# A change to a kernel

A Trainium2 kernel in raw Bass. Each change is traced through the code before it is run; then its result is given, and at the end why.

## The inputs

From the reference program:

~~~python
kernel_name = 'mk_rec_standalone_d1_rec_r8_55eb64'
_drawn_inputs = setup_inputs
def setup_inputs(seed: int=0):
    np.random.seed(seed)
    _w = jnp.asarray
    def _rec_inputs():
        import jax
        import jax.numpy as jnp
        _rk = jax.random.key(seed)
        r_x = -0.000849101 + 1.0004 * jax.random.normal(jax.random.fold_in(_rk, 1), (512, 39, 16), jnp.float32)
        return r_x
    r_x = _rec_inputs()
    def _L0_rec_setup():
        import jax, jax.numpy as jnp
        import numpy as np
        LAYER_SIZES = [128, 128, 128]
        F0 = 39
        D = 16
        B = 256
        key = jax.random.key(seed)
        ks = jax.random.split(key, 4)
        field_nums = [F0, LAYER_SIZES[0] // 2, LAYER_SIZES[1] // 2]
        x = jax.random.normal(ks[0], (B, F0, D), dtype=jnp.float32)
        W0 = jax.random.normal(ks[1], (F0 * field_nums[0], LAYER_SIZES[0]), dtype=jnp.float32) * 0.05
        W1 = jax.random.normal(ks[2], (F0 * field_nums[1], LAYER_SIZES[1]), dtype=jnp.float32) * 0.05
        W2 = jax.random.normal(ks[3], (F0 * field_nums[2], LAYER_SIZES[2]), dtype=jnp.float32) * 0.05
        b0 = jnp.zeros((LAYER_SIZES[0],), jnp.float32)
        b1 = jnp.zeros((LAYER_SIZES[1],), jnp.float32)
        b2 = jnp.zeros((LAYER_SIZES[2],), jnp.float32)
        return {'x': x, 'W0': W0, 'W1': W1, 'W2': W2, 'b0': b0, 'b1': b1, 'b2': b2}
    _L0_rec_all = _L0_rec_setup()
    _L0_rec_in = {k: v for k, v in _L0_rec_all.items() if k in ('W0', 'W1', 'W2', 'b0', 'b1', 'b2')}
    del _L0_rec_all
    return {'r_x': r_x, 'L0_rec_W0': _L0_rec_in['W0'], 'L0_rec_W1': _L0_rec_in['W1'], 'L0_rec_W2': _L0_rec_in['W2'], 'L0_rec_b0': _L0_rec_in['b0'], 'L0_rec_b1': _L0_rec_in['b1'], 'L0_rec_b2': _L0_rec_in['b2']}
def setup_inputs(seed=0):
    import zlib
    import numpy as np
    out = dict(_drawn_inputs(seed))
    spreads = {'L0_rec_b0': (0.0, 0.308), 'L0_rec_b1': (0.0, 0.481), 'L0_rec_b2': (0.0, 0.486)}
    factors = {}
    for name, (base, spread) in spreads.items():
        noise = np.random.default_rng([zlib.crc32(name.encode()), seed]).standard_normal(out[name].shape)
        drawn = base * np.exp(spread * noise) if base else spread * noise
        out[name] = jnp.asarray(drawn.astype(out[name].dtype))
    for name, factor in factors.items():
        out[name] = (out[name] * factor).astype(out[name].dtype)
    return out
~~~

## The kernel

This version passes the check below. Lines that stand in the diff are not repeated here, as marked.

~~~python
from contextlib import ExitStack
import concourse.bass as bass
from concourse import mybir
F32 = mybir.dt.float32
F32R = mybir.dt.float32r
ALU = mybir.AluOpType
ACT = mybir.ActivationFunctionType
AX_X = mybir.AxisListType.X
FIELDS = 39
DIM = 16
BATCH = 512
SIZE = 128
HALF = SIZE // 2
COLS = BATCH * DIM
N = 512
BLOCKS = COLS // N
PAIRS = BLOCKS // 2
BB = N // DIM
SHIFTS = FIELDS // 2 + 1
PER = 3
T0 = -(-SHIFTS // PER)
P0 = PER * FIELDS
P0_LAST = (SHIFTS - PER * (T0 - 1)) * FIELDS
# ... lines 24 to 40 stand in the diff
    if layer == 0:
# ... lines 42 to 58 stand in the diff
    with ExitStack() as ctx:
        def sb(name, shape, dt=F32):
            return ctx.enter_context(nc.sbuf_tensor(name, shape, dt))
        def psum(name, shape):
            return ctx.enter_context(nc.psum_tensor(name, shape, F32))
        def sem(name):
            return ctx.enter_context(nc.semaphore(name))
        w0 = sb("w0", [P0, T0, SIZE])
        w_whole = sb("w_whole", [128, N_WHOLE, SIZE])
        w_hi = sb("w_hi", [128, N_SPLIT, SIZE], F32R)
        w_lo = sb("w_lo", [128, N_SPLIT, SIZE], F32R)
# ... lines 70 to 78 stand in the diff
        z_lo = sb("z_lo", [128, LO_RING, G, N], F32R)
        direct = sb("direct", [128, 2, N])
# ... lines 81 to 91 stand in the diff
        w_staged = [None, sem("w1_staged"), sem("w2_staged")]
        w_whole_in = sem("w_whole_in")
        w_hi_made = sem("w_hi_made")
        w_lo_made = sem("w_lo_made")
# ... lines 96 to 130 stand in the diff
        def take(eng, z, hi, lo, layer, g):
            n = len(tiles_of(layer, g))
            rows = P0 if layer == 0 else 128
            if layer and g == G12 - 1:
                under = slice(HALF, 128)
                eng.tensor_tensor(lo[:, 0:n - 1, :], z[:, 0:n - 1, :], hi[:, 0:n - 1, :].bitcast(F32), ALU.subtract)
                return eng.tensor_tensor(hi[under, n - 1, :], z[under, n - 1, :], hi[under, n - 1, :].bitcast(F32),
                                         ALU.subtract)
            return eng.tensor_tensor(lo[0:rows, 0:n, :], z[0:rows, 0:n, :], hi[0:rows, 0:n, :].bitcast(F32),
                                     ALU.subtract)
        block = ctx.enter_context(nc.Block())
        @block.sync
        def _(sp):
            def load_shifted(j):
                for a in range(PER):
                    rows = slice(a * FIELDS, (a + 1) * FIELDS)
                    sp.dma_start(xrep[rows, :], x2[0:FIELDS, bass.ds(N * j, N)]).then_inc(xs_in, 16)
# ... lines 148 to 203 stand in the diff
            sp.dma_start(out[HALF:SIZE, :], sums01[0:HALF, :]).then_inc(out_sent, 16)
            sp.dma_start(out[SIZE:2 * SIZE, 0:done], sums2[:, 0:done]).then_inc(out_sent, 16)
            sp.wait_ge(summed, 2 * BLOCKS)
            sp.dma_start(out[SIZE:2 * SIZE, done:BATCH], sums2[:, done:BATCH]).then_inc(out_sent, 16)
            sp.wait_ge(out_sent, 64)
# ... lines 209 to 235 stand in the diff
                    dst = z_whole[0:rows, slot("W", pair, par, pos, WHOLE_RING), 0:n, :]
                elif kind == "P":
# ... lines 238 to 259 stand in the diff
                nc.vector.tensor_reduce(sums2[:, bass.ds(BB * j, BB)],
# ... lines 261 to 305 stand in the diff
                ready(pool, split_used, number - LO_RING + 1)
                take(nc.gpsimd, z_raw[:, slot("P", pair, par, pos, RAW_RING)],
# ... lines 308 to 355 stand in the diff
                    for t in ts:
                        mm = matmul(w0 if layer == 0 else w_whole, z, t, True, True)
                    mm.then_inc(whole_used, 1)
                    return
                pe.wait_ge(hi_made, before("PV", j, pos) + 1)
                hi = z_hi[:, slot("PV", pair, par, pos, HI_RING)]
                stacked = ts[-1] if layer and last_g else None
                ts = [t for t in ts if t != stacked]
                for t in ts:
                    matmul(w_hi, hi, t, True, False)
                for t in ts:
                    matmul(w_lo, hi, t, False, False)
                pe.wait_ge(lo_made[kind], number + 1)
                lo = z_lo[:, slot("PV", pair, par, pos, LO_RING)]
                for t in ts:
                    mm = matmul(w_hi, lo, t, False, stacked is None)
                if stacked is not None:
                    matmul(w_hi, hi, stacked, False, False)
# ... lines 374 to 397 stand in the diff
                act.wait_ge(made[kind], before(kind, j, pos) + 1)
                ready(act, split_used, before("PV", j, pos) - HI_RING + 1)
# ... lines 400 to 470 stand in the diff
    from concourse.bass_utils import run_bass_kernel_spmd
    x = np.asarray(r_x).transpose(1, 0, 2).reshape(FIELDS, COLS)
    w0 = np.asarray(L0_rec_W0).reshape(FIELDS, FIELDS, SIZE)
    w0a = np.zeros((PER, FIELDS, T0, SIZE), np.float32)
    w0b = np.zeros((PER, FIELDS, T0, SIZE), np.float32)
    f = np.arange(FIELDS)
    for s in range(SHIFTS):
        g = (f + s) % FIELDS
        w0a[s % PER, :, s // PER] = w0[f, g]
        if s:
            w0b[s % PER, :, s // PER] = w0[g, f]
    def tiled(w):
        w = np.concatenate([w, w[-HALF:]])
        return w.reshape(T12, 128, SIZE).transpose(1, 0, 2)
    def some(w, layer, whole):
        return w[:, [t for g, k in enumerate(KINDS[layer]) if (k == "W") == whole for t in tiles_of(layer, g)]]
    def swapped(w):
        return np.concatenate([w[..., HALF:], w[..., :HALF]], axis=-1)
    w1 = tiled(swapped(np.asarray(L0_rec_W1)))
    w2 = tiled(np.asarray(L0_rec_W2))
    arrays = {
        "x2": np.concatenate([x, x]),
        "w0a": w0a.reshape(P0, T0, SIZE),
        "w0b": w0b.reshape(P0, T0, SIZE),
        "w1": some(w1, 1, False),
        "w2": some(w2, 2, False),
        "w_rest": np.concatenate([some(w1, 1, True), some(w2, 2, True)], axis=1),
        "b": np.stack([np.asarray(L0_rec_b0), swapped(np.asarray(L0_rec_b1)), np.asarray(L0_rec_b2)], axis=1),
    }
    arrays = {k: np.ascontiguousarray(v) for k, v in arrays.items()}
    nc = bacc.Bacc("TRN2", target_bir_lowering=False, num_devices=1)
    args = [nc.dram_tensor(k, v.shape, F32, kind="ExternalInput").ap() for k, v in arrays.items()]
    out = nc.dram_tensor("out", (2 * SIZE, BATCH), F32, kind="ExternalOutput").ap()
    cin(nc, *args, out)
    r = run_bass_kernel_spmd(nc, [arrays], core_ids=[0])
    return np.ascontiguousarray(r.results[0]["out"].T)
~~~

## The check

Each version is built for the chip and then run in the instruction-level simulator with its race detector on. The run must end, and the outputs must be finite and agree with the reference within bounds. A version can fail by a data race, a semaphore race, a deadlock, NaN or inf, wrong values, a read of memory that it has not written, or a refusal by the build. The simulator fills memory that was never written with NaN and refuses most reads of bytes that still belong to an earlier tile. The race detector takes semaphore waits and drains, with what follows from them, as order. Queue order serves between TensorE's matmuls and transposes, except in the row-tile case below; on another engine it does not order a compute instruction's write after an earlier compute instruction's read, whatever the distance. It also counts as data races, when nothing orders them, two engines on one PSUM bank and 32-partition quadrant, reads included; two matmuls from different row tiles of one tiling mode into one bank and quadrant; and two Pool instructions in which different Q7 cores both read or both write the same 16 partitions, the cores being counted from each operand's start partition. A wait on an engine's compute instruction covers its earlier compute instructions. Most reads of SBUF or PSUM bytes last written under another tensor's name are refused, padding included.

## Change 1, to the kernel above

~~~diff
--- before.py
+++ after.py
@@ -24,17 +24,36 @@
 T12 = -(-FIELDS // 2)
 G = 2
 TILES = (T0, T12, T12)
-KINDS = ("PWPW", "PVPWPPPWPV", "WPVPPPWPPV")
-STEP = [(l, g, KINDS[l][g]) for l in (1, 0, 2) for g in range(len(KINDS[l]))]
-FIRST_STEP = [e for e in STEP if e[0] == 0]
-LAST_STEP = [e for e in STEP if e[0] != 0]
-WHOLE_RING, RAW_RING, PSUM_RING, HI_RING, LO_RING = 4, 4, 2, 6, 4
-TWICE = 4
-SUMS_AT = (2, 2)
+KINDS = ("PWPW", "PWPWPPVPPV", "PWPPVWPPPV")
+G12 = len(KINDS[1])
+SCHEDULE = "111121021021021021212222"
+WHOLE_RING, RAW_RING, HI_RING, LO_RING = 3, 4, 4, 3
 V_LAG = 2
-RELU2_AT = (1, 4)
-RELU0_AT = (2, 4)
+XREP_AT = 1
+RELU0_AT = 20
+RELU1_AT = 0
+RELU2_AT = 4
+SUM1_AT = 6
+SUM2_AT = 8
 assert KINDS[1][-1] == KINDS[2][-1] == "V"
+def steps():
+    seen, full = [0, 0, 0], []
+    for c in SCHEDULE:
+        layer = int(c)
+        full.append((layer, seen[layer], KINDS[layer][seen[layer]]))
+        seen[layer] += 1
+    assert seen == [len(k) for k in KINDS]
+    return full
+STEP = steps()
+def order(j):
+    if isinstance(j, int):
+        return [e for e in STEP if 0 <= j + (1, 0, -1)[e[0]] < BLOCKS]
+    return STEP
+def before(kinds, j, pos):
+    here = sum(e[2] in kinds for e in order(j)[:pos])
+    if isinstance(j, int):
+        return here + sum(e[2] in kinds for i in range(-1, j) for e in order(i))
+    return before(kinds, 1, 0) + (j - 1) * sum(e[2] in kinds for e in STEP) + here
 def tiles_of(layer, g):
     return range(G * g, min(G * g + G, TILES[layer]))
 def rows_of(layer, t):
@@ -42,17 +61,17 @@
         return P0 if t < T0 - 1 else P0_LAST
     return 128
 def weight_places():
-    place, n = {}, {"split": T0, "whole": 0}
-    for layer, g, kind in STEP:
+    place, n = {}, {"split": 0, "whole": 0}
+    for layer, g, kind in sorted(STEP):
         for t in tiles_of(layer, g):
-            if layer == 0:
-                place[layer, t] = t
-            elif kind != "W":
+            if kind != "W":
                 place[layer, t] = n["split"]
                 n["split"] += 1
-            else:
+            elif layer:
                 place[layer, t] = n["whole"]
                 n["whole"] += 1
+            else:
+                place[layer, t] = t
     return place, n["split"], n["whole"]
 PLACE, N_SPLIT, N_WHOLE = weight_places()
 def cin(nc, x2, w0a, w0b, w1, w2, w_rest, b, out):
@@ -70,9 +89,7 @@
         bias = sb("bias", [128, 3])
         xrep = sb("xrep", [P0, N])
         xshift = sb("xshift", [P0, T0, N])
-        G12 = len(KINDS[1])
-        xwide2 = sb("xwide2", [128, 2, G * TWICE, N])
-        xwide1 = sb("xwide1", [128, T12 - G * TWICE, N])
+        xwide = sb("xwide", [128, 2, T12, N])
         z_whole = sb("z_whole", [128, WHOLE_RING, G, N])
         z_raw = sb("z_raw", [128, RAW_RING, G, N])
         z_hi = sb("z_hi", [128, HI_RING, G, N], F32R)
@@ -81,11 +98,12 @@
         last = sb("last", [128, N])
         sums01 = sb("sums01", [128, BATCH])
         sums2 = sb("sums2", [128, BATCH])
-        acc = psum("acc", [128, 2, N])
+        acc = [psum(f"acc{l}", [128, N]) for l in range(3)]
         h = [psum("h0", [128, N]), psum("h1", [128, N])]
-        z_psum = psum("z_psum", [128, PSUM_RING, G, N])
-        stage = [None, xwide2[:, 1, 0:4, :].rearrange("p a (b s) -> p (a b) s", s=SIZE),
-                 xwide2[:, 1, 4:8, :].rearrange("p a (b s) -> p (a b) s", s=SIZE)]
+        xrep_psum = psum("xrep_psum", [128, N])
+        z_psum = psum("z_psum", [128, G, N])
+        stage = [None, xwide[:, 1, 0:4, :].rearrange("p a (b s) -> p (a b) s", s=SIZE),
+                 xwide[:, 1, 4:8, :].rearrange("p a (b s) -> p (a b) s", s=SIZE)]
         w0t = direct[:].rearrange("p a (b s) -> p (a b) s", s=SIZE)[0:P0, 0:T0, :]
         w0_in = sem("w0_in")
         w0_folded = sem("w0_folded")
@@ -96,35 +114,29 @@
         w1_lo_made = sem("w1_lo_made")
         bias_in = sem("bias_in")
         xs_in = sem("xs_in")
-        xw2_in = [[sem(f"xw_in{p}_{g}") for g in range(TWICE)] for p in range(2)]
-        xw1_in = {g: sem(f"xw_in_{g}") for g in range(TWICE, G12)}
+        xw_in = [[sem(f"xw_in{p}_{g}") for g in range(G12)] for p in range(2)]
         made = {k: sem(f"z_made_{k}") for k in "WPV"}
         hi_made = sem("hi_made")
         lo_made = {"P": sem("lo_made_P"), "V": sem("lo_made_V")}
         whole_used = sem("whole_used")
         split_used = sem("split_used")
+        xrep_ready = sem("xrep_ready")
         h_ready = [sem("h0_ready"), sem("h1_ready")]
         acc_read = [sem(f"acc_read{l}") for l in range(3)]
         summed = sem("summed")
         out_sent = sem("out_sent")
-        def order(j):
-            if isinstance(j, int) and j in (-1, BLOCKS - 1):
-                return FIRST_STEP if j < 0 else LAST_STEP
-            return STEP
-        def before(kinds, j, pos):
-            here = sum(e[2] in kinds for e in order(j)[:pos])
-            if isinstance(j, int) and j < 0:
-                return here
-            return sum(e[2] in kinds for e in FIRST_STEP) + j * sum(e[2] in kinds for e in STEP) + here
+        def step_of(pair, par):
+            return 2 * pair + 1 + par
         def slot(kinds, pair, par, pos, ring):
-            j = 2 * pair + par
-            return before(kinds, j if isinstance(j, int) else par, pos) % ring
-        for kinds, ring in (("W", WHOLE_RING), ("P", RAW_RING), ("V", PSUM_RING), ("PV", HI_RING), ("PV", LO_RING)):
+            j = step_of(pair, par)
+            return before(kinds, j if isinstance(j, int) else 1 + par, pos) % ring
+        for kinds, ring in (("W", WHOLE_RING), ("P", RAW_RING), ("PV", HI_RING), ("PV", LO_RING)):
             assert 2 * sum(e[2] in kinds for e in STEP) % ring == 0
-        def place_of(j, layer, g):
-            return [e[:2] for e in order(j)].index((layer, g))
-        def acc_of(layer, pair, par):
-            return acc[:, par if layer == 0 else 1 - par, :]
+        def place_of(j, layer):
+            return [e[:2] for e in order(j)].index((layer, len(KINDS[layer]) - 1))
+        def made_all(j, layer):
+            kind = KINDS[layer][-1]
+            return made[kind], before(kind, j, place_of(j, layer)) + 1
         def ready(eng, semaphore, value, needed=0):
             if not isinstance(value, int) or value > 0:
                 eng.wait_ge(semaphore, value)
@@ -148,56 +160,46 @@
                     src = bass.AP(x2.tensor, x2.offset + COLS * a + N * j,
                                   [[COLS, FIELDS], [PER * COLS, T0], [1, N]])
                     sp.dma_start(xshift[rows, :, :], src).then_inc(xs_in, 16)
-            def load_wide(dst, landed, j, g):
+            def load_wide(j, half, g):
                 for e in range(2):
                     first, apart = (2 * G * g + e, 2) if (g, e) != (G12 - 1, 1) else (FIELDS - 2, 1)
                     src = bass.AP(x2.tensor, x2.offset + COLS * first + N * j,
                                   [[0, HALF], [apart * COLS, G], [1, N]])
-                    sp.dma_start(dst[HALF * e:HALF * (e + 1), :, :], src).then_inc(landed, 16)
-            def load_twice(j, par, g):
-                load_wide(xwide2[:, par, G * g:G * (g + 1), :], xw2_in[par][g], j, g)
-            def load_once(j, g):
-                load_wide(xwide1[:, G * (g - TWICE):G * (g + 1 - TWICE), :], xw1_in[g], j, g)
-            def refill(pair, par, far=True):
-                j = 2 * pair + par
-                if far:
-                    pos = place_of(j, 0, len(KINDS[0]) - 1)
-                    kind = order(j)[pos][2]
-                    sp.wait_ge(made[kind], before(kind, j, pos) + 1)
-                    load_shifted(j + 2)
-                for g in range(G12):
-                    if g < TWICE and not far:
-                        continue
-                    pos = place_of(j, 2, g)
-                    kind = order(j)[pos][2]
-                    sp.wait_ge(made[kind], before(kind, j, pos) + 1)
-                    if g < TWICE:
-                        load_twice(j + 2, par, g)
-                    else:
-                        load_once(j + 1, g)
+                    sp.dma_start(xwide[HALF * e:HALF * (e + 1), half, G * g:G * (g + 1), :],
+                                 src).then_inc(xw_in[half][g], 16)
+            def refill(pair, par):
+                j = step_of(pair, par)
+                for pos, (layer, g, kind) in enumerate(order(j)):
+                    if layer == 0 and g == len(KINDS[0]) - 1 and not (isinstance(j, int) and j + 2 >= BLOCKS):
+                        sp.wait_ge(*made_all(j, 0))
+                        load_shifted(j + 2)
+                    if layer == 2 and not (isinstance(j, int) and j + 1 >= BLOCKS):
+                        sp.wait_ge(made[kind], before(kind, j, pos) + 1)
+                        load_wide(j + 1, par, g)
             sp.dma_start(w0[:], w0a).then_inc(w0_in, 16)
             sp.dma_start(w0t, w0b).then_inc(w0_in, 16)
             load_shifted(0)
             sp.dma_start(bias[:], b).then_inc(bias_in, 16)
             sp.dma_start(stage[1][:, 0:SPLIT_COUNT[1], :], w1).then_inc(w_staged[1], 16)
             for g in range(G12):
-                if g < TWICE:
-                    load_twice(0, 0, g)
-                else:
-                    load_once(0, g)
+                load_wide(0, 0, g)
                 if g == 1:
                     sp.dma_start(w_whole[:], w_rest).then_inc(w_whole_in, 16)
             sp.dma_start(stage[2][:, 0:SPLIT_COUNT[2], :], w2).then_inc(w_staged[2], 16)
-            ready(sp, made[KINDS[0][-1]], before(KINDS[0][-1], -1, len(KINDS[0])))
+            sp.wait_ge(*made_all(-1, 0))
             load_shifted(1)
-            sp.wait_ge(w_lo_made, 2)
+            for g in range(4, G12):
+                load_wide(1, 1, g)
             sp.wait_ge(w1_lo_made, 1)
-            for g in range(TWICE):
-                load_twice(1, 1, g)
-            with sp.Fori(0, PAIRS - 1) as pair:
+            sp.wait_ge(w_lo_made, len(SPLIT0) + 1)
+            for g in range(4):
+                load_wide(1, 1, g)
+            refill(-1, 1)
+            with sp.Fori(0, PAIRS - 2) as pair:
                 for par in range(2):
                     refill(pair, par)
-            refill(PAIRS - 1, 0, far=False)
+            for par in range(2):
+                refill(PAIRS - 2, par)
             done = BATCH - BB
             sp.wait_ge(summed, 2 * BLOCKS - 1)
             sp.dma_start(out[0:HALF, :], sums01[HALF:SIZE, :]).then_inc(out_sent, 16)
@@ -209,27 +211,27 @@
         @block.vector
         def _(dve):
             def products(pair, par, pos):
-                j = 2 * pair + par
+                j = step_of(pair, par)
                 layer, g, kind = order(j)[pos]
                 n = len(tiles_of(layer, g))
                 rows = P0 if layer == 0 else 128
                 if layer == 0:
                     if g == 0:
                         dve.wait_ge(xs_in, 32 * PER * (j + 2))
-                    in0 = xrep[:, None, :].to_broadcast([P0, n, N])
+                        dve.wait_ge(xrep_ready, j + 2)
+                    in0 = xrep_psum[0:P0, None, :].to_broadcast([P0, n, N])
                     in1 = xshift[:, G * g:G * g + n, :]
+                elif layer == 1:
+                    if g == 0:
+                        dve.wait_ge(h_ready[0], 2 * (j + 1))
+                    dve.wait_ge(xw_in[1 - par][g], 32 * (pair + par + 1))
+                    in0 = h[0][:, None, :].to_broadcast([128, n, N])
+                    in1 = xwide[:, 1 - par, G * g:G * g + n, :]
                 else:
                     if g == 0:
-                        dve.wait_ge(h_ready[layer - 1], 2 * (j + 1))
-                    in0 = h[layer - 1][:, None, :].to_broadcast([128, n, N])
-                    if g < TWICE:
-                        in1 = xwide2[:, par, G * g:G * g + n, :]
-                        if layer == 1:
-                            dve.wait_ge(xw2_in[par][g], 32 * (pair + 1))
-                    else:
-                        in1 = xwide1[:, G * (g - TWICE):G * (g - TWICE) + n, :]
-                        if layer == 1:
-                            dve.wait_ge(xw1_in[g], 32 * (j + 1))
+                        dve.wait_ge(h_ready[1], 2 * j)
+                    in0 = h[1][:, None, :].to_broadcast([128, n, N])
+                    in1 = xwide[:, par, G * g:G * g + n, :]
                 number = before(kind, j, pos)
                 if kind == "W":
                     ready(dve, whole_used, number - WHOLE_RING + 1)
@@ -238,22 +240,22 @@
                     ready(dve, lo_made["P"], number - RAW_RING + 1)
                     dst = z_raw[0:rows, slot("P", pair, par, pos, RAW_RING), 0:n, :]
                 else:
-                    ready(dve, lo_made["V"], number - PSUM_RING + 1)
-                    dst = z_psum[0:rows, slot("V", pair, par, pos, PSUM_RING), 0:n, :]
+                    ready(dve, lo_made["V"], number)
+                    dst = z_psum[0:rows, 0:n, :]
                 nc.vector.tensor_tensor(dst, in0, in1, ALU.mult).then_inc(made[kind], 1)
             def subtract(pair, par, pos):
-                j = 2 * pair + par
+                j = step_of(pair, par)
                 layer, g, _ = order(j)[pos]
                 number = before("PV", j, pos)
                 dve.wait_ge(hi_made, number + 1)
                 ready(dve, split_used, number - LO_RING + 1)
-                take(nc.vector, z_psum[:, slot("V", pair, par, pos, PSUM_RING)],
+                take(nc.vector, z_psum,
                      z_hi[:, slot("PV", pair, par, pos, HI_RING)],
                      z_lo[:, slot("PV", pair, par, pos, LO_RING)], layer, g).then_inc(lo_made["V"], 1)
-            def sum_direct(j, par):
+            def sum_direct(j, half):
                 dve.wait_ge(acc_read[1], j + 1)
                 nc.vector.tensor_reduce(sums01[:, bass.ds(BB * j, BB)],
-                                        direct[:, par, :].rearrange("p (b d) -> p b d", d=DIM),
+                                        direct[:, half, :].rearrange("p (b d) -> p b d", d=DIM),
                                         AX_X, ALU.add).then_inc(summed, 1)
             def sum_last(j):
                 dve.wait_ge(acc_read[2], j + 1)
@@ -261,45 +263,44 @@
                                         last[:].rearrange("p (b d) -> p b d", d=DIM),
                                         AX_X, ALU.add).then_inc(summed, 1)
             def step(pair, par):
-                j = 2 * pair + par
-                late = [(V_LAG - 1, pair + par - 1, 1 - par, len(STEP) - 1)]
-                if isinstance(j, int) and j == 0:
-                    late = []
+                j = step_of(pair, par)
+                late = []
+                if (not isinstance(j, int) or j > 0) and order(j - 1)[-1][2] == "V":
+                    late.append((V_LAG - 1, pair + par - 1, 1 - par, len(order(j - 1)) - 1))
                 for pos, (layer, g, kind) in enumerate(order(j)):
-                    if (layer, g) == (2, 0):
-                        while late:
-                            subtract(*late.pop(0)[1:])
+                    while late and (kind == "V" or pos > late[0][0]):
+                        subtract(*late.pop(0)[1:])
+                    if pos == SUM1_AT and not (isinstance(j, int) and j < 1):
+                        sum_direct(j - 1, par)
+                    if pos == SUM2_AT and not (isinstance(j, int) and j < 2):
+                        sum_last(j - 2)
                     products(pair, par, pos)
-                    while late and pos >= late[0][0]:
-                        subtract(*late.pop(0)[1:])
                     if kind == "V":
                         late.append((pos + V_LAG, pair, par, pos))
-                    if (layer, g) == SUMS_AT:
-                        sum_direct(j, par)
-                        if not isinstance(j, int) or j > 0:
-                            sum_last(j - 1)
-                assert [p[3] for p in late] == [len(order(j)) - 1]
+                for p in late[:-1] if order(j)[-1][2] == "V" else late:
+                    subtract(*p[1:])
             dve.wait_ge(w0_in, 32)
             nc.vector.tensor_tensor(w0[:], w0[:], w0t, ALU.add).then_inc(w0_folded, 1)
-            for pos in range(len(FIRST_STEP)):
-                products(-1, 1, pos)
+            for pos in range(len(order(-1))):
+                products(-1, 0, pos)
             a, n = SPLIT_FROM[1], SPLIT_COUNT[1]
-            dve.wait_ge(w_hi_made, 2)
+            dve.wait_ge(w_hi_made, len(SPLIT0) + 1)
             nc.vector.tensor_tensor(w_lo[:, a:a + n, :], stage[1][:, 0:n, :], w_hi[:, a:a + n, :].bitcast(F32),
                                     ALU.subtract).then_inc(w1_lo_made, 1)
-            step(0, 0)
-            step(0, 1)
+            step(-1, 1)
+            for par in range(2):
+                step(0, par)
             with dve.Fori(1, PAIRS - 1) as pair:
                 for par in range(2):
                     step(pair, par)
-            step(PAIRS - 1, 0)
-            step(PAIRS - 1, 1)
-            subtract(PAIRS - 1, 1, len(LAST_STEP) - 1)
+            for par in range(2):
+                step(PAIRS - 1, par)
+            subtract(PAIRS - 1, 1, len(order(BLOCKS)) - 1)
             sum_last(BLOCKS - 1)
         @block.gpsimd
         def _(pool):
             def subtract(pair, par, pos):
-                j = 2 * pair + par
+                j = step_of(pair, par)
                 layer, g, _ = order(j)[pos]
                 number = before("PV", j, pos)
                 pool.wait_ge(hi_made, number + 1)
@@ -308,48 +309,43 @@
                      z_hi[:, slot("PV", pair, par, pos, HI_RING)],
                      z_lo[:, slot("PV", pair, par, pos, LO_RING)], layer, g).then_inc(lo_made["P"], 1)
             def step(pair, par):
-                j = 2 * pair + par
+                j = step_of(pair, par)
                 for pos, (layer, g, kind) in enumerate(order(j)):
-                    if (layer, g) == (0, 0) and isinstance(j, int) and j == 0:
-                        split(2, stage[2][:, 0:SPLIT_COUNT[2], :], 128)
+                    if (layer, g) == (1, 4) and isinstance(j, int) and j == 0:
+                        split(stage[2][:, 0:SPLIT_COUNT[2], :], SPLIT_FROM[2], SPLIT_COUNT[2], 128, len(SPLIT0) + 2)
                     if kind == "P":
                         subtract(pair, par, pos)
-            def split(layer, raw, rows):
-                a, n = SPLIT_FROM[layer], SPLIT_COUNT[layer]
-                pool.wait_ge(w_hi_made, layer + 1)
+            def split(raw, a, n, rows, hi_count):
+                pool.wait_ge(w_hi_made, hi_count)
                 nc.gpsimd.tensor_tensor(w_lo[0:rows, a:a + n, :], raw, w_hi[0:rows, a:a + n, :].bitcast(F32),
                                         ALU.subtract).then_inc(w_lo_made, 1)
-            split(0, w0[:, 0:SPLIT_COUNT[0], :], P0)
-            step(-1, 1)
-            step(0, 0)
-            step(0, 1)
-            with pool.Fori(1, PAIRS - 1) as pair:
+            for i, (a, ts) in enumerate(SPLIT0):
+                split(w0[:, ts[0]:ts[-1] + 1, :], a, len(ts), P0, i + 1)
+            for par in range(2):
+                step(-1, par)
+            with pool.Fori(0, PAIRS - 1) as pair:
                 for par in range(2):
                     step(pair, par)
-            step(PAIRS - 1, 0)
-            step(PAIRS - 1, 1)
+            for par in range(2):
+                step(PAIRS - 1, par)
         @block.tensor
         def _(pe):
             def contract(pair, par, pos):
-                j = 2 * pair + par
+                j = step_of(pair, par)
                 layer, g, kind = order(j)[pos]
                 ts = tiles_of(layer, g)
                 last_g = g == len(KINDS[layer]) - 1
-                dst = acc_of(layer, pair, par)
+                dst = acc[layer][:, :]
                 number = before(kind, j, pos)
                 def matmul(w, z, t, first, final):
                     rows = rows_of(layer, t)
                     return nc.tensor.matmul(dst, w[0:rows, PLACE[layer, t], :], z[0:rows, t - G * g, :],
                                             start=first and t == 0,
                                             stop=final and t == TILES[layer] - 1)
-                if g == 0 and layer == 1:
-                    pe.wait_ge(acc_read[0], j + 1)
-                elif g == 0 and layer == 2:
-                    if isinstance(j, int) and j == 0:
-                        pe.wait_ge(w_lo_made, 2)
-                    pe.wait_ge(acc_read[1], j + 1)
-                elif g == 0:
-                    ready(pe, acc_read[2], j)
+                if g == 0:
+                    if layer == 2 and isinstance(j, int) and j == 1:
+                        pe.wait_ge(w_lo_made, len(SPLIT0) + 1)
+                    ready(pe, acc_read[layer], j + (1, 0, -1)[layer])
                 if kind == "W":
                     pe.wait_ge(made["W"], number + 1)
                     z = z_whole[:, slot("W", pair, par, pos, WHOLE_RING)]
@@ -374,24 +370,25 @@
                     mm = matmul(w_lo, hi, stacked, False, True)
                 mm.then_inc(split_used, 1)
             def step(pair, par):
-                for pos in range(len(order(2 * pair + par))):
+                for pos in range(len(order(step_of(pair, par)))):
                     contract(pair, par, pos)
             pe.wait_ge(w0_folded, 1)
-            pe.wait_ge(w_lo_made, 1)
-            step(-1, 1)
+            pe.wait_ge(w_lo_made, len(SPLIT0))
+            step(-1, 0)
             pe.wait_ge(w_whole_in, 16)
             pe.wait_ge(w1_lo_made, 1)
-            step(0, 0)
-            step(0, 1)
+            step(-1, 1)
+            for par in range(2):
+                step(0, par)
             with pe.Fori(1, PAIRS - 1) as pair:
                 for par in range(2):
                     step(pair, par)
-            step(PAIRS - 1, 0)
-            step(PAIRS - 1, 1)
+            for par in range(2):
+                step(PAIRS - 1, par)
         @block.scalar
         def _(act):
             def high_part(pair, par, pos):
-                j = 2 * pair + par
+                j = step_of(pair, par)
                 layer, g, kind = order(j)[pos]
                 n = len(tiles_of(layer, g))
                 rows = P0 if layer == 0 else 128
@@ -400,71 +397,85 @@
                 if kind == "P":
                     src = z_raw[0:rows, slot("P", pair, par, pos, RAW_RING), 0:n, :]
                 else:
-                    src = z_psum[0:rows, slot("V", pair, par, pos, PSUM_RING), 0:n, :]
+                    src = z_psum[0:rows, 0:n, :]
                 nc.scalar.copy(z_hi[0:rows, slot("PV", pair, par, pos, HI_RING), 0:n, :], src).then_inc(hi_made, 1)
             def relu(dst, src, layer, rows):
                 return nc.scalar.activation(dst, src, ACT.Relu, bias=bias[rows, layer:layer + 1])
-            def wait_acc(layer, j, step_j):
-                pos = place_of(step_j, layer, len(KINDS[layer]) - 1)
+            def wait_acc(layer, j):
                 if KINDS[layer][-1] == "W":
-                    act.wait_ge(whole_used, before("W", step_j, pos) + 1)
+                    act.wait_ge(whole_used, before("W", j, place_of(j, layer)) + 1)
                 else:
-                    act.wait_ge(split_used, before("PV", step_j, pos) + 1)
-            def relu0(pair, par):
-                j = 2 * pair + par
-                wait_acc(0, j + 1, j)
-                a = acc_of(0, pair, par)
+                    act.wait_ge(split_used, before("PV", j, place_of(j, layer)) + 1)
+            def copy_xrep(j):
+                act.wait_ge(xs_in, 32 * PER * (j + 2))
+                if not isinstance(j, int) or j >= 0:
+                    act.wait_ge(*made_all(j - 1, 0))
+                nc.scalar.copy(xrep_psum[0:P0, :], xrep[:, :]).then_inc(xrep_ready, 1)
+            def relu0(j, half):
+                wait_acc(0, j)
+                if not isinstance(j, int) or j >= 0:
+                    act.wait_ge(*made_all(j, 1))
+                a = acc[0]
                 relu(h[0][0:HALF, :], a[0:HALF, :], 0, slice(0, HALF)).then_inc(h_ready[0], 1)
                 relu(h[0][HALF:, :], a[0:HALF, :], 0, slice(0, HALF)).then_inc(h_ready[0], 1)
-                relu(direct[HALF:, 1 - par, :], a[HALF:, :], 0, slice(HALF, SIZE)).then_inc(acc_read[0], 1)
-            def relu1(pair, par):
-                j = 2 * pair + par
-                wait_acc(1, j, j)
-                a = acc_of(1, pair, par)
+                relu(direct[HALF:, half, :], a[HALF:, :], 0, slice(HALF, SIZE)).then_inc(acc_read[0], 1)
+            def relu1(j, half):
+                wait_acc(1, j - 1)
+                if not isinstance(j, int) or j > 1:
+                    act.wait_ge(*made_all(j - 1, 2))
+                a = acc[1]
                 relu(h[1][0:HALF, :], a[HALF:, :], 1, slice(HALF, SIZE)).then_inc(h_ready[1], 1)
                 relu(h[1][HALF:, :], a[HALF:, :], 1, slice(HALF, SIZE)).then_inc(h_ready[1], 1)
-                relu(direct[0:HALF, par, :], a[0:HALF, :], 1, slice(0, HALF)).then_inc(acc_read[1], 1)
-            def relu2(pair, par):
-                j = 2 * pair + par
-                wait_acc(2, j, j)
-                relu(last[:], acc_of(2, pair, par), 2, slice(0, SIZE)).then_inc(acc_read[2], 1)
+                relu(direct[0:HALF, half, :], a[0:HALF, :], 1, slice(0, HALF)).then_inc(acc_read[1], 1)
+            def relu2(j):
+                wait_acc(2, j - 1)
+                relu(last[:], acc[2][:, :], 2, slice(0, SIZE)).then_inc(acc_read[2], 1)
             def step(pair, par):
-                j = 2 * pair + par
+                j = step_of(pair, par)
+                def has(low, high):
+                    return not isinstance(j, int) or low <= j <= high
                 for pos, (layer, g, kind) in enumerate(order(j)):
-                    if (layer, g) == RELU2_AT and not (isinstance(j, int) and j == 0):
-                        relu2(pair + par - 1, 1 - par)
-                    if (layer, g) == (0, 0) and isinstance(j, int) and j == 0:
+                    if pos == XREP_AT and has(0, BLOCKS - 2):
+                        copy_xrep(j)
+                    if pos == RELU0_AT and has(1, BLOCKS - 2):
+                        relu0(j, par)
+                    if pos == RELU1_AT and has(1, BLOCKS):
+                        relu1(j, par)
+                    if pos == RELU2_AT and has(2, BLOCKS):
+                        relu2(j)
+                    if isinstance(j, int) and j == 0 and (layer, g) == (1, 4):
                         split_layer(2)
-                    if (layer, g) == (2, 0):
-                        relu1(pair, par)
-                    if (layer, g) == RELU0_AT and not (isinstance(j, int) and j == BLOCKS - 1):
-                        relu0(pair, par)
                     if kind != "W":
                         high_part(pair, par, pos)
-            def split(layer, raw, a, n, rows):
+                if isinstance(j, int) and j == 0:
+                    relu0(j, par)
+            def split(raw, a, n, rows):
                 nc.scalar.copy(w_hi[0:rows, a:a + n, :], raw).then_inc(w_hi_made, 1)
             def split_layer(layer):
                 act.wait_ge(w_staged[layer], 16)
-                split(layer, stage[layer][:, 0:SPLIT_COUNT[layer], :], SPLIT_FROM[layer],
-                      SPLIT_COUNT[layer], 128)
+                split(stage[layer][:, 0:SPLIT_COUNT[layer], :], SPLIT_FROM[layer], SPLIT_COUNT[layer], 128)
+            copy_xrep(-1)
             act.wait_ge(w0_folded, 1)
-            split(0, w0[:, 0:SPLIT_COUNT[0], :], SPLIT_FROM[0], SPLIT_COUNT[0], P0)
-            for pos, (_, _, kind) in enumerate(FIRST_STEP):
+            for a, ts in SPLIT0:
+                split(w0[:, ts[0]:ts[-1] + 1, :], a, len(ts), P0)
+            for pos, (_, _, kind) in enumerate(order(-1)):
                 if kind != "W":
-                    high_part(-1, 1, pos)
+                    high_part(-1, 0, pos)
             split_layer(1)
             act.wait_ge(bias_in, 16)
-            relu0(-1, 1)
-            step(0, 0)
-            step(0, 1)
+            relu0(-1, 0)
+            step(-1, 1)
+            for par in range(2):
+                step(0, par)
             with act.Fori(1, PAIRS - 1) as pair:
                 for par in range(2):
                     step(pair, par)
-            step(PAIRS - 1, 0)
-            step(PAIRS - 1, 1)
-            relu2(PAIRS - 1, 1)
-SPLIT_FROM = [min([PLACE[l, t] for _l, g, k in STEP if _l == l and k != "W" for t in tiles_of(l, g)]) for l in range(3)]
-SPLIT_COUNT = [T0] + [sum(len(tiles_of(l, g)) for _l, g, k in STEP if _l == l and k != "W") for l in (1, 2)]
+            for par in range(2):
+                step(PAIRS - 1, par)
+            relu2(BLOCKS + 1)
+SPLIT_FROM = [0] + [min([PLACE[l, t] for _l, g, k in STEP if _l == l and k != "W" for t in tiles_of(l, g)]) for l in range(3)]
+SPLIT_COUNT = [sum(len(tiles_of(l, g)) for _l, g, k in STEP if _l == l and k != "W") for l in range(3)]
+SPLIT0 = [(PLACE[0, tiles_of(0, g)[0]], tiles_of(0, g)) for g, k in enumerate(KINDS[0]) if k != "W"]
 def kernel(r_x, L0_rec_W0, L0_rec_W1, L0_rec_W2, L0_rec_b0, L0_rec_b1, L0_rec_b2):
     import numpy as np
     import concourse.bacc as bacc
~~~

### Trace

1. Hunks in order.
- Constants: new `KINDS`, a string `SCHEDULE`, rings 3/4/4/3, `steps`, `order` and `before` at module level.
- `weight_places`: walks `sorted(STEP)`, and split places start from 0 with layer 0 packed in.
- Buffers: `xwide` replaces `xwide1` and `xwide2`. PSUM becomes three `acc` tensors, `h0`, `h1`, `xrep_psum` and a one-slot `z_psum`.
- Semaphores: `xw_in[2][G12]` and `xrep_ready`, with `step_of` = 2*pair+1+par.
- Sync: `load_wide(j, half, g)`, a new `refill`, and new prologue waits.
- Vector: `xrep_psum` operand, halves of `xwide`, sums at positions 6 and 8, a new prologue with `SPLIT_FROM[1]`.
- Pool: `split` takes explicit places, with `SPLIT0` for layer 0 and `SPLIT_FROM[2]` for layer 2.
- Tensor: `acc[layer]`, waits on `acc_read[layer]` and `w_lo_made`.
- Scalar: `copy_xrep`, shifted relus, `SPLIT0` loop, `split_layer`.
- Tail: `SPLIT_FROM`, `SPLIT_COUNT` and `SPLIT0` redefined.

2. Counts. `SCHEDULE` reads 1111 21 021 021 021 021 21 2222, so 4 zeros, 10 ones and 10 twos, 24 in all; the assert in `steps` holds. Per full step W = 6, P = 14, V = 4, PV = 18. Over two steps 12%3, 28%4, 36%4 and 36%3 are all 0, so the ring asserts hold.

3. Space in PSUM: 3 + 2 + 1 + 2 = 8 banks, exactly the eight available. In SBUF per partition: w0 3584, w_whole 8*512 = 4096, w_hi and w_lo 36*512 = 18432 each, bias 12, xrep 2048, xshift 14336, xwide 81920, z_whole 12288, z_raw 16384, z_hi 16384, z_lo 12288, direct 4096, last 2048, sums 4096. The total is 210444 bytes against about 212992 usable (208 KiB). It fits, with about 2.5 KB to spare.

4. Split places. `for layer, g, kind in sorted(STEP)` handles layer 0 first. Groups 0 and 2 of "PWPW" are split: tiles 0,1 take places 0,1 and tiles 4,5 take places 2,3. Layer 1 has eight split groups, 16 tiles, at places 4..19. Layer 2 has 16 tiles at 20..35. `N_SPLIT` = 36. `SPLIT0` = [(0, tiles 0..1), (2, tiles 4..5)], consistent with that.

5. Do the split starts agree? The line is `SPLIT_FROM = [0] + [min([...]) for l in range(3)]`. The comprehension gives three values, 0, 4, 20, for layers 0, 1, 2. With the leading 0 the list is [0, 0, 4, 20]. So `SPLIT_FROM[1]` = 0, where layer 1's first place is 4, and `SPLIT_FROM[2]` = 4, where layer 2's is 20. `SPLIT_COUNT` comes from `range(3)` without a prefix and is [4, 16, 16], correctly indexed. The functions read these at call time from the module, so the shifted list is what they use.

6. Where does layer 1's split land? On Scalar, `split_layer(1)` calls `split(stage[1]..., SPLIT_FROM[1], SPLIT_COUNT[1], 128)`, writing `w_hi[0:128, 0:16, :]`. That covers places 0..3, which hold layer 0's high weights. On Vector, `a, n = SPLIT_FROM[1], SPLIT_COUNT[1]` makes the subtract write `w_lo[:, 0:16, :]`.

7. Is that Scalar write ordered after the readers of places 0..3? Tensor runs `step(-1, 0)`, contracting layer 0: groups 0 and 2 read `w_hi` and `w_lo` at places 0..3. Before `split_layer(1)` Scalar waits on `xs_in`, `w0_folded`, made P up to 2, and `w_staged[1]` >= 16. In `high_part(-1, 0, pos)` the wait `ready(act, split_used, number - HI_RING + 1)` has values 0-4+1 = -3 and 1-4+1 = -2, so no wait is emitted. The W groups' products wait on `whole_used` only above 0, and numbers 0 and 1 give -2 and -1: none again. Thus nothing Scalar waits on carries Tensor's matmuls. `relu0(-1, 0)`, which does wait through `wait_acc`, comes after `split_layer(1)`. The write to `w_hi[:, 0:4]` and the matmuls that read it are unordered. This is a data race on every schedule as the detector counts order.

8. Pool in the same stretch: `split(w0[...], a, len(ts), P0, i + 1)` reads `w_hi[0:P0, 0:2]` and `[0:P0, 2:4]` after `w_hi_made` 1 and 2. Scalar overwrites those places at its third `w_hi_made` without a wait on `w_lo_made`. That is a second unordered pair.

9. Vector: `dve.wait_ge(w_hi_made, len(SPLIT0) + 1)` is 3, then it writes `w_lo[:, 0:16]`. Pool writes `w_lo[0:P0, 0:4]` and increments `w_lo_made`, on which Vector does not wait. The layer 0 products, numbers 0 and 1 of P, wait for `lo_made["P"]` at -3 and -2, so none. This is an unordered write against a write, and also against Tensor's reads of `w_lo` after `w_lo_made` 2.

10. Layer 2's split writes `w_hi[:, 4:20]` at j = 0 before (1, 4). Tensor reads places 4..7 for layer 1's groups 0 and 2 in that same step. For P, numbers 2 and 3, Scalar's `ready` value is at most 0, so these reads are not awaited either: another race, and wrong layer 1 weights besides.

11. Places 20..35 of `w_hi` and `w_lo` are written by nobody. Layer 2 first reads them at j = 1 in `step(0, 0)`, after `w_lo_made` 3. A read of unwritten memory follows, but a whole step later than the pairs of steps 7 to 9.

12. Other parts, briefly. `xwide`: j = 0 layer 1 uses half 0 with value 32*(−1+1+1) = 32, met by `load_wide(0, 0, g)`. Half 1 is refilled for block 1 after `w1_lo_made` 1 and `w_lo_made` 3, so the stage is free; groups 4..9 lie in tile slots 8..19, clear of stage slots 0..7. Layer 2 at j = 1 uses half 0, still block 0.

13. Could a deadlock come first? `split_layer(2)` needs only `w_staged[2]`, loaded in the prologue. Pool's matching split waits `w_hi_made` 4, which Scalar reaches before its (1, 4) high part. `relu0` at position 20 follows layer 1's last group at index 19, and for j = 0 it runs at the end. Last step j = 16 has 10 entries, so positions 6 and 8 exist for the sums. No cycle shows.

14. Is the write legal? `w_hi[:, 0:16]` and `w_hi[:, 4:20]` lie inside 36 places, so the build has nothing to refuse. `xrep_psum` is read by Vector as the only PSUM tensor input beside SBUF `xshift`, which satisfies the PSUM rule in the Trainium skill's "PSUM — Partial Sum Buffer". Scalar writes it as fp32, a 4-byte dtype.

15. Weighing: the shifted `SPLIT_FROM` makes Scalar, Vector, Pool and Tensor touch places 0..3 without order in the first step, certain for a detector working on waits. Unwritten places 20..35 and swapped weights come later. The forecast is a data race on `w_hi` or `w_lo`, with the unwritten read as the main alternative.

Verdict before the run: it fails with a data race (chance of passing: 2 in 100).

### Result

The version failed with a data race.

~~~text
RaceCondition: Single-core race (core 0)
WRITE(w_hi) without proper synchronization with prior op READ(w_hi) which is Pool instruction #6, but this WRITE is only synchronized with Pool instructions through #4.
Prior Instruction I-1207 :  PL TensorTensor wait:S[w_hi_made]>=1 out=[dt.float32r@w_lo_set:[[4608, 117], [1, 256]]] in=[dt.float32@w0_set:[[896, 117], [1, 256]], dt.float32@w_hi_set:[[4608, 117], [1, 256]]] op=AluOpType.subtract  update:S[w_lo_made]++1
Current Instruction I-2659 : ACT TensorCopy wait:S[w1_staged]>=16 out=[dt.float32r@w_hi_set:[[4608, 128], [1, 2048]]] in=[dt.float32@xwide_set+10240:[[20480, 128], [1, 2048]]]  update:S[w_hi_made]++1
~~~

## Trying a fix

Step 8: Pool's I-1207 reads `w_hi` places 0..1 (256 elements), and Scalar's I-2659 overwrites places 0..15 (2048) unordered. Step 5's shifted `SPLIT_FROM` caused it. Removing the leading `[0]` gives [0, 4, 20], which also cures steps 7 and 9 to 11; waits would leave wrong weights.

~~~diff
--- before.py
+++ after.py
@@ -474,5 +474,5 @@
                 step(PAIRS - 1, par)
             relu2(BLOCKS + 1)
-SPLIT_FROM = [0] + [min([PLACE[l, t] for _l, g, k in STEP if _l == l and k != "W" for t in tiles_of(l, g)]) for l in range(3)]
+SPLIT_FROM = [min([PLACE[l, t] for _l, g, k in STEP if _l == l and k != "W" for t in tiles_of(l, g)]) for l in range(3)]
 SPLIT_COUNT = [sum(len(tiles_of(l, g)) for _l, g, k in STEP if _l == l and k != "W") for l in range(3)]
 SPLIT0 = [(PLACE[0, tiles_of(0, g)[0]], tiles_of(0, g)) for g, k in enumerate(KINDS[0]) if k != "W"]
~~~

The splits now cover places 0..3, 4..19 and 20..35 of `w_hi` and `w_lo`, each written once, and Tensor's waits on `w_lo_made` and `w1_lo_made` come before its reads. No buffer, count or semaphore changes. The risk is a second fault that the early race hid, in the refills, the relus or the sums. Recounting their waits shows the `direct`, `last`, `xwide` and `xrep_psum` reuses ordered and no cycle, so a pass is likely. Chance of passing: 90 in 100.

The patched version passed the check.

The run confirms that the wrong start was the only fault the check meets; the patched version was not run on a chip. The patch cures the fault: it adds no wait and gives up no overlap or part of the change. The printed `SPLIT_COUNT` and `SPLIT0` are indexed correctly, so no other place needs mending. The run does not test one by one the removed faults of steps 7 and 9 to 11.

## Why change 1 failed

By the check's rule, only waits, drains and what follows from them order two engines. Before the change, the list held one start per layer, so each layer's split wrote its own places and needed no wait on readers of another layer's.

A chip would be harmed too. The Trainium skill's "Trainium Architecture — The Big Picture" calls unsynchronised concurrent access a real hazard. Whatever the timing, layers 1 and 2 also multiply by misplaced or never-written weights (chip behaviour not run).

The trace in hindsight. The forecast was right. Step 5 decided it by evaluating the list, and step 8 names the very pair reported. The result settles that this pair is met first. The pairs in steps 7, 9 and 10 and the unwritten places in step 11 follow from the same wrong starts. No run reports them separately, and the patched version has none of them. Its pass also bears out that the buffers fit, as step 3 found, and it agrees with the `xwide` counts in step 12 and the absence of a cycle in step 13.

To carry over. When a change rewrites a per-layer table of start offsets, evaluate the list element by element and check each written range against the places assigned to that layer. A write that lands on another layer's range may have no wait guarding it, because disjoint places never needed one.
